# A change to a kernel

A Trainium2 kernel in raw Bass. Each change is traced through the code before it is run; then its result is given, and at the end why.

## The kernel

This version passes the check below. Parts that the changes do not touch are left out, as marked.

~~~python
import math
from contextlib import ExitStack
import concourse.bass as bass
from concourse import mybir
F32 = mybir.dt.float32
F16 = mybir.dt.float16
I32 = mybir.dt.int32
ALU = mybir.AluOpType
ACT = mybir.ActivationFunctionType
AX = mybir.AxisListType
P = 128
EPS = 1e-5
def wait(eng, sem, value):
    if not (isinstance(value, int) and value <= 0):
        eng.wait_ge(sem, value)
def build_layer(nc, x, src, dst, W_l, b_l, W_r, wq, bq, wk, bk, wv, bv, wo, bo,
                Wr, br, W1, b1, W2, b2, gamma, beta, out):
    N, D = x.shape
    E = src.shape[0]
    NE, _, F = W1.shape
    C = D // P
# ... lines 22 to 24 left out
    QT = 4
    QR = QT * P
    NQ = N // QR
    TAIL = N - NQ * QR
    TAILS = [min(P, TAIL - P * s) for s in range(math.ceil(TAIL / P))]
    BN = 2 * P
    NB = math.ceil(N / BN)
    ET = math.ceil(E / P)
    TB = 34
    LAST = ET - (NB - 1) * TB
    NCH = math.ceil(ET / P)
    TCOLS = NB * TB
# ... lines 37 to 42 left out
    WIN = P
    LO = [15 * (k // 2) + 7 * (k % 2) - 60 for k in range(TB)]
# ... lines 45 to 52 left out
    with ExitStack() as ctx:
        def sb(name, shape, dtype=F32):
            return ctx.enter_context(nc.sbuf_tensor(name, shape, dtype))
        def sem(name):
            return ctx.enter_context(nc.semaphore(name))
# ... lines 58 to 67 left out
        bq_c, bq1_c = sb("bq_c", [P, C]), sb("bq1_c", [P, C])
        br_r = sb("br_r", [1, NE])
        ident, ones = sb("ident", [P, P]), sb("ones", [P, P])
        ones_h = sb("ones_h", [P, P], F16)
        iota_f = sb("iota_f", [P, WIN])
        rstd_a, nmr_a = sb("rstd_a", [P, (NQ + 1) * QT]), sb("nmr_a", [P, (NQ + 1) * QT])
        ysum = sb("ysum", [P, C, NB])
        flag = sb("flag", [1, 1], I32)
        cntp = sb("cntp", [P, 1])
        idxb = sb("idxb", [P, TB], I32)
        mv, bst = sb("mv", [P, QT, 2]), sb("bst", [P, QT, 6])
        rstd2, nmr2 = sb("rstd2", [P, QT]), sb("nmr2", [P, QT])
        rc = sb("rc", [P, BN])
        idx = edges[:, 0:TCOLS].bitcast(I32)
        rel = edges[:, TCOLS:2 * TCOLS]
        def mat(n):
            return mats[:, n * C * D:(n + 1) * C * D].rearrange("p (c d) -> p c d", c=C)
        wk_s, wq_s, wv_s, wo_s, wlT, wrT = (mat(n) for n in range(6))
        msgs = ring[:, 0:TB * PARTS * D // 2].bitcast(F16).rearrange("p (k s d) -> p k s d", s=PARTS, d=D)
        oh = ohh[:, :].rearrange("p (k w) -> p k w", w=WIN)
        at = {"yT": 8 * C * BN, "ring": 0}
        def early(n, whole="yT"):
            at[whole] += n
            return (yT if whole == "yT" else ring)[:, at[whole] - n:at[whole]]
        KXW = D + 1
        xin = [early(QT * D).rearrange("p (s d) -> p s d", d=D) for _ in range(2)]
        xnb = [early(QT * KXW).rearrange("p (s d) -> p s d", d=KXW) for _ in range(2)]
        xTb = [early(C * QR).rearrange("p (c t) -> p c t", c=C) for _ in range(2)]
        xp = [early(QT * PARTS * D // 2, "ring").bitcast(F16).rearrange("p (s d) -> p s d", d=PARTS * D) for _ in range(2)]
        xs = early(QT * D, "ring").rearrange("p (s d) -> p s d", d=D)
        kb1 = [early(2 * D) for _ in range(2)]
        ek = [early(2 * D) for _ in range(2)]
        phi = early(QT * D).rearrange("p (s d) -> p s d", d=D)
        kx_s = early(C * KXW).rearrange("p (c d) -> p c d", c=C)
        kxT = early(C * D).rearrange("p (c d) -> p c d", c=C)
        ks_r = early(D)[0:1, :]
        kvT = early(C * P).rearrange("p (c d) -> p c d", c=C)
        inside = [early(TCOLS) for _ in range(2)]
        raw = inside[0][:, 0:NCH * P].bitcast(I32).rearrange("p (c e) -> p c e", e=P)
        rawf = inside[1][:, 0:NCH * P].rearrange("p (c e) -> p c e", e=P)
        offs = early(TCOLS, "ring").bitcast(I32)
# ... lines 109 to 114 stand in the diff
        g_parts = early(PARTS * D // 2, "ring").bitcast(F16)
        g_row = early(GW, "ring")
        g_src = early(1, "ring").bitcast(I32)
        g_dst = early(1, "ring")
        g_dsts = early(P, "ring")
        g_same = early(P, "ring")
        g_before = early(P, "ring")
        g_later = early(P, "ring")
        g_dup, g_pad, g_dup2, g_gap, g_dump = (early(1, "ring") for _ in range(5))
        g_dump_i, g_to = early(1, "ring").bitcast(I32), early(1, "ring").bitcast(I32)
        g_sum = early(GW, "ring")
        g_back = early(GW, "ring")
        g_cnt = early(1, "ring")
        g_mean = early(D, "ring")
        g_out = early(PARTS * D // 2, "ring").bitcast(F16)
        g_node_i, g_node = early(NB, "ring").bitcast(I32), early(NB, "ring")
        g_p, g_ra, g_rb, g_rc = (early(1, "ring") for _ in range(4))
# ... lines 132 to 147 left out
             for t in (mats[:, 2 * C * F:2 * C * F + QT * D], edges[:, NF * D:NF * D + QT * D])]
        b2_b = ohh[:, 0:4 * D].bitcast(F32).rearrange("p (e d) -> p e d", e=2)
        b2a = ohh[:, 4 * D:6 * D].bitcast(F32)
        b2m = ohh[:, 6 * D:8 * D].bitcast(F32)
        y_in = [work[:, u * QT * D:(u + 1) * QT * D].rearrange("p (s d) -> p s d", d=D) for u in range(2)]
        x1_in = [work[:, (2 + u) * QT * D:(3 + u) * QT * D].rearrange("p (s d) -> p s d", d=D) for u in range(2)]
        pa = ctx.enter_context(nc.psum_tensor("pa", [P, 2, 512], F32))
        pc = ctx.enter_context(nc.psum_tensor("pc", [P, 2, 512], F32))
# ... lines 156 to 162 stand in the diff
            xr_loaded xn2_ready xt2_turned xt2_ready q_made eq_made phq_made nrm_made nrm_eps nrm_rec qhat_made
            cnt_max cnt_rec r0_made r0b_made o_made g1_made x1a_made x1_made d_bn d_mv d_rstd d_stats
            y_made yt_turned yt_ready x1_stored y_stored
            route_step route_exp logits_made ysum_made mean_made picked gates_made gates_spread gates_taken
            experts_loaded w2_scaled b2_step b2_made yin_loaded0 yin_loaded1 yb_made xb_made
            h_made h_act o5_made z_made f_bn f_mv f_rstd f_stats zn_made f_scaled fin_made out_stored0 out_stored1
            g_iota g_zeroed g_src_set g_loaded g_row_made g_split g_to_made g_taken g_added g_back_loaded g_mean_made g_mean_stored
            g_replaced g_done g_dsts_made g_turned g_same_made g_summed g_consts g_tests g_dup_made g_dup2_made
# ... lines 171 to 174 left out
        def quad_io(eng, table, tile, q, signal, store):
            if isinstance(q, int) and q == NQ:
# ... lines 177 to 179 left out
            for a, b in pairs:
                (eng.dma_start(b, a) if store else eng.dma_start(a, b)).then_inc(signal, 16)
        def quad_dmas(q, u):
            if isinstance(q, int) and q == NQ:
                return 16 * (NQ // 2 + len(TAILS))
            return (q - u) * 8 + 16
        def block_io(eng, table, tile, d, signal, store):
            t3 = tile.rearrange("p (s d) -> p s d", d=D)
            if isinstance(d, int) and d == NB - 1:
                pairs = [(t3[0:n, t, :], table[d * BN + t * P:d * BN + t * P + n, :]) for t, n in enumerate(TAILS)]
            else:
                pairs = [(t3, table[bass.ds(d * BN, BN), :].rearrange("(s p) d -> p s d", p=P))]
            for a, b in pairs:
# ... lines 193 to 208 stand in the diff
            with eng.Fori(1, (NB - 3) // 2) as i:
                body(2 * i + 1, 1)
                body(2 * i + 2, 0)
            for b in range(NB - 2, NB + 1):
                body(b, b % 2)
        def batch_tiles(b, q):
            k0, k1 = BATCH[q]
            return range(k0, min(k1, LAST) if isinstance(b, int) and b == NB - 1 else k1)
        def batch_gathers(b, q):
            k0, k1 = BATCH[q]
            if isinstance(b, int) and b == NB - 1:
                return 16 * ((k1 - k0) * b + len(batch_tiles(b, q)))
            return 16 * (k1 - k0) * (b + 1)
        def is_int(v, n):
            return isinstance(v, int) and v == n
        def whole(q):
            return [(slice(t, t + 1), n) for t, n in enumerate(TAILS)] if is_int(q, NQ) else [(slice(0, QT), P)]
        minus1 = sb("minus1", [P, 1])
        nv, nh, ny = sb("nv", [P, QT]), sb("nh", [P, QT]), sb("ny", [P, QT])
# ... lines 228 to 231 left out
        W_LOADS = 16 * 13
        NG = math.ceil(NCH / 4)
        def hbank(f):
            return (pa if f % 4 < 2 else pc)[:, f % 2, :]
        def bc(v, n):
            return v.unsqueeze(1).to_broadcast([P, n, v.shape[1]])
        def pair(v):
            return v.rearrange("p (a d) -> p a d", a=2)
        def if_general(eng, program):
            eng.wait_ge(s["flag_set"], 1)
            bad = eng.value_load(flag[0:1, 0:1], min_val=0, max_val=1)
            with eng.If(bad):
                if program:
                    program(eng)
                eng.wait_ge(s["g_done"], 1)
# ... lines 247 to 250 left out
        def general_pool(pool):
            pool.iota(g_dump_i, pattern=[[0, 1]], base=GT * P, channel_multiplier=1).then_inc(s["g_iota"], 1)
            pool.iota(g_node_i, pattern=[[BN, NB]], base=0, channel_multiplier=1).then_inc(s["g_iota"], 1)
            pool.affine_select(out=g_later, in_=ones[:, :], compare_op=ALU.is_gt, fill=0.0, base=0,
                               pattern=[[-1, P]], channel_multiplier=1).then_inc(s["g_iota"], 1)
# ... lines 256 to 258 left out
            with pool.Fori(0, ET) as t:
# ... lines 260 to 267 left out
                pool.indirect_dma_start(out=sum_rows[:, :], out_offset=bass.IndirectOffsetOnAxis(ap=g_to, axis=0),
                                        in_=g_sum, in_offset=None, compute_op=ALU.add).then_inc(s["g_added"], 16)
# ... lines 270 to 282 left out
        def general_pe(pe):
            with pe.Fori(0, ET) as t:
                pe.wait_ge(s["g_dsts_made"], t + 1)
                nc.tensor.transpose(pa[:, 0, 0:P], g_dsts, ident[:, :]).then_inc(s["g_turned"], 1)
                pe.wait_ge(s["g_same_made"], t + 1)
                pe.wait_ge(s["g_row_made"], t + 1)
                nc.tensor.matmul(pa[:, 1, 0:GW], g_same, g_row, start=True, stop=True).then_inc(s["g_summed"], 1)
        def general_dve(dve):
# ... lines 291 to 297 left out
            with dve.Fori(0, ET) as t:
                V.tensor_tensor(g_dst, rel[:, bass.ds(t, 1)], offs[:, bass.ds(t, 1)], ALU.add)
                V.tensor_copy(g_src, idx[:, bass.ds(t, 1)]).then_inc(s["g_src_set"], 1)
# ... lines 301 to 303 left out
                V.tensor_scalar(g_same, pa[:, 0, 0:P], g_dst, None, ALU.is_equal).then_inc(s["g_same_made"], 1)
# ... lines 305 to 310 left out
                V.tensor_tensor(g_gap, g_dump, g_dst, ALU.subtract).then_inc(s["g_tests"], 1)
                dve.wait_ge(s["g_tests"], t + 1)
                V.tensor_reduce(g_dup, g_before, AX.X, ALU.max).then_inc(s["g_dup_made"], 1)
# ... lines 314 to 319 left out
                V.tensor_copy(g_sum, pa[:, 1, 0:GW]).then_inc(s["g_taken"], 1)
                dve.wait_ge(s["g_added"], 16 * t + 16)
            with dve.Fori(0, GT) as t:
# ... lines 323 to 327 left out
                V.tensor_scalar(g_mean, g_back[:, 0:D], g_cnt, None, ALU.mult).then_inc(s["g_mean_made"], 1)
                dve.wait_ge(s["g_mean_made"], t + 1)
                for n in range(PARTS):
# ... lines 331 to 333 left out
                    if n < PARTS - 1:
                        V.tensor_tensor(g_mean, g_mean, part, ALU.subtract).then_inc(s["g_split"], 1)
# ... lines 336 to 344 left out
            V.tensor_scalar(idx3[:, :, TILE_B], g_node, float(P), N - 1.0, ALU.add, ALU.min)
            V.tensor_scalar(idx3[:, :, TILE_C], g_node, float(P), N - 1.0, ALU.add, ALU.min)
            V.tensor_scalar(g_ra, g_p, P - 1.0, None, ALU.is_lt)
            V.tensor_scalar(g_rc, g_p, P - 1.0, BN - LO[TILE_C], ALU.is_equal, ALU.mult)
            V.tensor_scalar(g_rb, g_p, 2.0, None, ALU.add).then_inc(s["g_index"], 1)
            dve.wait_ge(s["g_index"], 2)
            V.tensor_scalar(g_rc, g_rc, -1.0, None, ALU.add)
            V.tensor_tensor(g_rb, g_rb, g_ra, ALU.mult).then_inc(s["g_index"], 1)
            dve.wait_ge(s["g_index"], 3)
            V.tensor_scalar(g_rb, g_rb, -1.0, None, ALU.add).then_inc(s["g_index"], 1)
            dve.wait_ge(s["g_index"], 4)
            for tile, v in ((TILE_A, g_p), (TILE_B, g_rb), (TILE_C, g_rc)):
                ins = V.tensor_copy(rel3[:, :, tile], v.to_broadcast([P, NB]))
# ... lines 358 to 361 left out
        def _(sp):
            def edge_list(lst):
                full, rest = (NCH - 1) * P, ET - (NCH - 1) * P
                sp.dma_start(raw[:, 0:NCH - 1, :], lst[0:full * P].rearrange("(c p e) -> p c e", p=P, e=P))\
                    .then_inc(s["raw_loaded"], 16)
                sp.dma_start(raw[0:rest - 1, NCH - 1, :], lst[full * P:(ET - 1) * P].rearrange("(p e) -> p e", e=P))\
                    .then_inc(s["raw_loaded"], 16)
                sp.dma_start(raw[rest - 1:rest, NCH - 1, 0:E - (ET - 1) * P],
                             lst[(ET - 1) * P:E].rearrange("(a e) -> a e", a=1)).then_inc(s["raw_loaded"], 16)
            quad_io(sp, x, xin[0], 0, s["x_loaded0"], False)
            quad_io(sp, x, xin[1], 1, s["x_loaded1"], False)
            sp.wait_ge(s["raw_padded"], 1)
            edge_list(dst)
            def stage1(q, u):
                sp.wait_ge(s["xn_ready"], q + 1)
                if not (isinstance(q, int) and q + 2 > NQ):
# ... lines 378 to 387 stand in the diff
                    block_io(sp, x, xr, 0, s["xr_loaded"], False)
                    return
                d = b - 1
                sp.wait_ge(s["r0_made"], d + 1)
                if not is_int(b, NB):
                    block_io(sp, x, xr, b, s["xr_loaded"], False)
                sp.wait_ge(s["x1_made"], d + 1)
                block_io(sp, x1_rows, x1, d, s["x1_stored"], True)
                sp.wait_ge(s["y_made"], d + 1)
                block_io(sp, y_rows, yr, d, s["y_stored"], True)
            over_blocks(sp, stage3)
            sp.wait_ge(s["picked"], 1)
            for n in range(2):
                e = sp.value_load(pick[0:1, n:n + 1], min_val=0, max_val=NE - 1)
                sp.dma_start(W1_s[:, n, :, :], W1[bass.ds(e, 1), :, :].rearrange("a (c p) f -> p (a c) f", p=P))\
                    .then_inc(s["experts_loaded"], 16)
                sp.dma_start(W2_r[:, n * FC:(n + 1) * FC, :],
                             W2[bass.ds(e, 1), :, :].rearrange("a (c p) d -> p (a c) d", p=P))\
                    .then_inc(s["experts_loaded"], 16)
                sp.dma_start(b1_c[:, n, :], b1[bass.ds(e, 1), :].rearrange("a (c p) -> p (a c)", p=P),
                             allow_slow_non_contiguous=True)\
                    .then_inc(s["experts_loaded"], 16)
                sp.dma_start(b2_b[:, n, :], b2[bass.ds(e, 1), :].rearrange("a d -> (a d)").partition_broadcast(P))\
                    .then_inc(s["experts_loaded"], 16)
            sp.wait_ge(s["x1_stored"], block_dmas(NB - 1))
            sp.wait_ge(s["y_stored"], block_dmas(NB - 1))
            def stage5(q, u):
                if is_int(q, 0):
                    for v in range(2):
                        quad_io(sp, y_rows, y_in[v], v, s[f"yin_loaded{v}"], False)
                        quad_io(sp, x1_rows, x1_in[v], v, s[f"yin_loaded{v}"], False)
                sp.wait_ge(s["fin_made"], q + 1)
                quad_io(sp, out, x1_in[u], q, s[f"out_stored{u}"], True)
                if not (isinstance(q, int) and q + 2 > NQ):
                    quad_io(sp, y_rows, y_in[u], q + 2, s[f"yin_loaded{u}"], False)
                    sp.wait_ge(s[f"out_stored{u}"], quad_dmas(q, u))
                    quad_io(sp, x1_rows, x1_in[u], q + 2, s[f"yin_loaded{u}"], False)
            over_quads(sp, stage5)
            for u in range(2):
                sp.wait_ge(s[f"out_stored{u}"], quad_dmas(NQ - 1 + (u == 0), u))
# ... lines 428 to 435 stand in the diff
                               pattern=[[-1, P]], channel_multiplier=1).then_inc(s["ident_set"], 1)
            for t, m in ((wq_s, wq), (wv_s, wv), (wo_s, wo), (wraw[0], W_l), (wraw[1], W_r), (Wr_s, Wr)):
                pool.dma_start(t[:, :, :], m.rearrange("(c p) n -> p c n", p=P)).then_inc(s["w_loaded"], 16)
            for t, v in ((bl_b, b_l), (bo_b, bo), (gamma_b, gamma), (beta_b, beta)):
                pool.dma_start(t[:, :], v.partition_broadcast(P)).then_inc(s["w_loaded"], 16)
            for t, v in ((bv_r, bv), (br_r, br)):
# ... lines 442 to 447 stand in the diff
                pool.sem_inc(s["quad_started"], 1)
                for v, n in whole(q):
                    ins = pool.tensor_scalar(xs[0:n, v, :], xnb[u][0:n, v, 0:D], XS, None, ALU.mult)
                ins.then_inc(s["xs_made"], 1)
                pool.wait_ge(s["xs_made"], q + 1)
                pool.wait_ge(s["hi_made"], q + 1)
# ... lines 454 to 460 stand in the diff
            def stage3(b, u):
                if is_int(b, NB):
                    return
                for q in range(NBT):
                    if not batch_tiles(b, q):
                        continue
                    pool.wait_ge(s["idx_ready"], NBT * b + q + 1)
                    wait(pool, s["batch_used"], NBT * (b - 1) + q + 1)
# ... lines 469 to 475 left out
            def stage5(q, u):
                tail = is_int(q, NQ)
# ... lines 478 to 481 left out
                pool.tensor_tensor(y_in[u][:, 0:n, :], y_in[u][:, 0:n, :],
                                   b2m[:, :].unsqueeze(1).to_broadcast([P, n, D]), ALU.add).then_inc(s["yb_made"], 1)
                pool.tensor_tensor(x1_in[u][:, 0:n, :], x1_in[u][:, 0:n, :],
                                   beta_b[:, :].unsqueeze(1).to_broadcast([P, n, D]), ALU.add)\
                    .then_inc(s["xb_made"], 1)
            over_quads(pool, stage5)
        @block.scalar
        def _(act):
            def exp_keys(q, u):
                for pr in range(1 if is_int(q, NQ) else 2):
                    act.wait_ge(s["kb_made"], 2 * q + pr + 1)
                    nc.scalar.activation(ek[pr], kb1[pr], ACT.Exp, bias=minus1[:, :]).then_inc(s["ek_made"], 1)
            def normalise(q, u):
                tiles = list(enumerate(TAILS)) if is_int(q, NQ) else [(t, P) for t in range(QT)]
                act.wait_ge(s["p1_stats"], q + 1)
                if not (isinstance(q, int) and q < 2):
                    act.wait_ge(s["lo_made"], q - 1)
# ... lines 499 to 503 left out
                ins.then_inc(s["xn_ready"], 1)
                act.wait_ge(s["xn_ready"], q + 1)
# ... lines 506 to 509 left out
                ins.then_inc(s["hi_made"], 1)
            def take_turned(q, u):
                act.wait_ge(s["xt_turned"], q + 1)
                w = TAIL if is_int(q, NQ) else QR
                nc.scalar.activation(xTb[u][:, :, 0:w], pd[:, 0:2, 0:w], ACT.Copy).then_inc(s["xt_made"], 1)
            def stage1(q, u):
                exp_keys(q, u)
                if not is_int(q, NQ):
                    take_turned(q + 1, 1 - u)
                if not (isinstance(q, int) and q + 2 > NQ):
                    normalise(q + 2, u)
# ... lines 521 to 530 stand in the diff
                    return
                if not is_int(b, 0):
                    act.wait_ge(s[f"gathered{q}"], batch_gathers(b - 1, q))
                nc.scalar.activation(idxb[:, ks[0]:ks[-1] + 1], idx[:, bass.ds(b * TB + ks[0], len(ks))], ACT.Copy)\
                    .then_inc(s["idx_ready"], 1)
            if_general(act, None)
            act.wait_ge(s["raw_taken"], 2 * math.ceil(NCH / 4))
            for q in range(NBT):
                indices(0, q)
            def stage3(b, u):
# ... lines 541 to 545 left out
                tail = is_int(d, NB - 1)
                rows = list(enumerate(TAILS)) if tail else [(0, P), (1, P)]
                more = not (isinstance(b, int) and b + 1 >= NB)
                act.wait_ge(s["xr_loaded"], block_dmas(d))
                wait(act, s["r0_made"], d)
# ... lines 551 to 556 left out
                w = TAIL if tail else BN
                nc.scalar.activation(pair(xT2)[:, :, 0:w], pair(pd[:, 0, :])[:, :, 0:w], ACT.Copy)\
# ... lines 559 to 563 left out
                wait(act, s["qhat_made"], d)
                wait(act, s["o_made"], d)
# ... lines 566 to 576 left out
                wait(act, s["y_stored"], 16 * d)
                wait(act, s["yt_turned"], d)
# ... lines 579 to 602 left out
            nc.scalar.activation(rt[:, R_G, 1:2], rt[:, R_M, 2:3], ACT.Exp).then_inc(s["route_exp"], 1)
            def hidden(q, u):
                w = TAIL if is_int(q, NQ) else QR
                wait(act, s["o5_made"], 2 * q - 2)
# ... lines 607 to 612 left out
            def stage5(q, u):
# ... lines 614 to 616 left out
                for t, n in (enumerate(TAILS) if is_int(q, NQ) else [(t, P) for t in range(QT)]):
# ... lines 618 to 620 left out
            over_quads(act, stage5)
        @block.tensor
        def _(pe):
            mm = nc.tensor.matmul
            def add_keys(q, u):
                tiles = list(enumerate(TAILS)) if is_int(q, NQ) else [(t, P) for t in range(QT)]
                for t, n in tiles:
                    if t % 2 == 0:
                        pe.wait_ge(s["phi_made"], 2 * q + t // 2 + 1)
                    for c in range(C):
                        ins = mm(pc[:, c, 0:KXW], phi[0:n, t, c * P:(c + 1) * P], xnb[u][0:n, t, :],
                                 start=is_int(q, 0) and t == 0, stop=is_int(q, NQ) and t == len(TAILS) - 1)
                ins.then_inc(s["kx_done"], 1)
            def stage1(q, u):
                tiles = list(enumerate(TAILS)) if is_int(q, NQ) else [(t, P) for t in range(QT)]
                pe.wait_ge(s["xn_ready"], q + 1)
                for t, n in tiles:
                    for c in range(C):
                        ins = nc.tensor.transpose(pd[:, c, t * P:t * P + n], xnb[u][0:n, t, c * P:(c + 1) * P],
                                                  ident[0:n, 0:n])
                ins.then_inc(s["xt_turned"], 1)
                if not is_int(q, 0):
                    add_keys(q - 1, 1 - u)
                else:
                    pe.wait_ge(s["wk_loaded"], 32)
                pe.wait_ge(s["xt_made"], q + 1)
                for pr in range(len(tiles) // 2):
                    for t, n in tiles[2 * pr:2 * pr + 2]:
                        for c in range(C):
# ... lines 650 to 678 stand in the diff
                for fc in range(C):
                    nc.tensor.transpose(pd[:, 0, fc * D + c * P:fc * D + (c + 1) * P],
                                        kx_s[:, c, fc * P:(fc + 1) * P], ident[:, :])
                ins = nc.tensor.transpose(pd[0:1, 1, c * P:(c + 1) * P], kx_s[:, c, D:D + 1], ident[:, :])
            ins.then_inc(s["kxT_made"], 1)
            pe.wait_ge(s["kxT_taken"], 1)
            for c in range(C):
                o = pd[:, 2, c * P:(c + 1) * P]
                for fc in range(C):
                    mm(o, wv_s[:, fc, c * P:(c + 1) * P], kxT[:, fc, c * P:(c + 1) * P], start=fc == 0, stop=False)
                ins = mm(o, bv_r[0:1, c * P:(c + 1) * P], ks_r[0:1, c * P:(c + 1) * P], start=False, stop=True)
            ins.then_inc(s["kv_made"], 1)
            pe.wait_ge(s["kv_taken"], 1)
            for c in range(C):
                ins = mm(pd[:, 3, c * D:(c + 1) * D], kvT[:, c, :], wo_s[:, c, :], start=True, stop=True)
# ... lines 694 to 696 left out
            def turn_xn(d):
                pe.wait_ge(s["xn2_ready"], d + 1)
                wait(pe, s["nrm_eps"], d)
                for h in range(2):
                    n = TAILS[h] if is_int(d, NB - 1) else P
                    for c in range(C):
                        ins = nc.tensor.transpose(pd[:, 0, c * BN + h * P:c * BN + h * P + n],
                                                  xn2[0:n, h * D + c * P:h * D + (c + 1) * P], ident[0:n, 0:n])
                ins.then_inc(s["xt2_turned"], 1)
            def queries(d):
                pe.wait_ge(s["xt2_ready"], d + 1)
                wait(pe, s["yt_ready"], d)
                for o in range(C):
                    for c in range(C):
                        ins = mm(pd[:, 1, o * BN:(o + 1) * BN], wq_s[:, c, o * P:(o + 1) * P],
                                 xT2[:, c * BN:(c + 1) * BN], start=c == 0, stop=c == C - 1)
# ... lines 713 to 719 left out
            def products(d):
                pe.wait_ge(s["agg_taken"], d + 1)
                pe.wait_ge(s["qhat_made"], d + 1)
                wait(pe, s["x1_made"], d)
# ... lines 724 to 742 left out
            def stage3(b, u):
# ... lines 744 to 748 left out
                for q in range(NBT):
                    ks = batch_tiles(b, q)
                    for k in ks:
# ... lines 752 to 762 left out
                        for db, c0, c1, o0 in parts:
                            v = (u + db) % 2
                            first = (db == 1 and LO[k - 1] + WIN <= BN) or (is_int(b, 0) and k == 0)
                            if db == 1 and first:
                                wait(pe, s["agg_taken"], b)
# ... lines 768 to 786 left out
            mm(pd[:, 1, 0:2], ones[0:1, :], gates[0:1, :], start=True, stop=True).then_inc(s["gates_spread"], 1)
            def hidden(q, u):
                w = TAIL if is_int(q, NQ) else QR
                for f in range(NF):
                    wait(pe, s["h_act"], NF * q + f - 3)
                    e, fc = divmod(f, FC)
                    for c in range(C):
# ... lines 794 to 799 left out
                        ins = mm(o, W1_s[:, e, c, fc * P:(fc + 1) * P], rhs, start=c == 0, stop=c == C - 1)
# ... lines 801 to 803 left out
            def stage5(q, u):
                if not is_int(q, NQ):
# ... lines 806 to 810 left out
                wait(pe, s["z_made"], 2 * q - 2)
                tiles = list(enumerate(TAILS)) if is_int(q, NQ) else [(t, P) for t in range(QT)]
                for t, n in tiles:
                    for f in range(NF):
                        ins = mm(pd[0:n, 2 * u + t // 2, (t % 2) * D:(t % 2 + 1) * D], hT[u][:, f, t * P:t * P + n],
# ... lines 816 to 818 left out
            over_quads(pe, stage5)
        @block.vector
        def _(dve):
            V = nc.vector
            V.memset(minus1[:, :], -1.0)
# ... lines 824 to 826 left out
            V.memset(mask, 0.0)
            V.memset(rel[:, NCH * P:TCOLS], -1.0)
            V.memset(idx[:, NCH * P:TCOLS], 0)
            for u in range(2):
                V.memset(xnb[u][:, :, D:KXW], 1.0)
            V.memset(ones[:, :], 1.0).then_inc(s["mask_step"], 1)
            dve.wait_ge(s["mask_step"], 1)
            for h in range(P // HD):
# ... lines 835 to 844 stand in the diff
                    ins = V.bn_stats(bst[0:n, t, :], v)
                ins.then_inc(s[bn], 1)
                dve.wait_ge(s[bn], value)
                dve.sem_inc(s["stats_read"], 1)
                for t, (v, n) in enumerate(tiles):
                    ins = V.bn_aggr(mv[0:n, t, :], bst[0:n, t, :])
                ins.then_inc(s[m], 1)
                dve.wait_ge(s[m], value)
                k = len(tiles)
                v, h, ys, yi = nv[:, 0:k], nh[:, 0:k], rs, ny[:, 0:k]
# ... lines 855 to 859 left out
                then(V.tensor_scalar(v, mv[:, 0:k, 1], EPS, None, ALU.add))
                then(V.tensor_scalar(h.bitcast(I32), v.bitcast(I32), 1, None, ALU.logical_shift_right))
                then(V.tensor_scalar(yi.bitcast(I32), h.bitcast(I32), -1.0, float(0x5F3759DF), ALU.mult, ALU.add))
                for n in range(NEWTON):
                    then(V.tensor_tensor(h, yi, yi, ALU.mult))
                    then(V.scalar_tensor_tensor(out=h, in0=h, scalar=-0.5, in1=v, op0=ALU.mult, op1=ALU.mult))
                    then(V.scalar_tensor_tensor(out=ys if n == NEWTON - 1 else yi, in0=h, scalar=1.5, in1=yi,
                                                op0=ALU.add, op1=ALU.mult))
                V.scalar_tensor_tensor(out=nm, in0=mv[:, 0:k, 0], scalar=-1.0, in1=rs, op0=ALU.mult, op1=ALU.mult)\
                    .then_inc(s[done], 1)
            def keys(q):
                np_ = 1 if is_int(q, NQ) else 2
                wait(dve, s["phi_made"], 2 * q)
                for pr in range(np_):
# ... lines 874 to 879 stand in the diff
            def quad_stats(q, u):
                tiles = list(enumerate(TAILS)) if is_int(q, NQ) else [(t, P) for t in range(QT)]
                dve.wait_ge(s[f"x_loaded{u}"], quad_dmas(q, u))
# ... lines 883 to 925 stand in the diff
            for c in range(C):
                V.tensor_scalar(KS_s[:, c, :], mask, kx_s[:, c, D:D + 1], None, ALU.mult)
            dve.wait_ge(s["kxT_made"], 1)
            V.tensor_copy(kxT, pair(pd[:, 0, :]))
            V.tensor_copy(ks_r, pd[0:1, 1, 0:D]).then_inc(s["kxT_taken"], 1)
            dve.wait_ge(s["kv_made"], 1)
            V.tensor_tensor(kvT, pair(pd[:, 2, 0:C * P]), bc(mask, 2), ALU.mult).then_inc(s["kv_taken"], 1)
            dve.wait_ge(s["m_made"], 1)
            V.tensor_copy(M_s[:, :, :], pair(pd[:, 3, :])).then_inc(s["m_taken"], 1)
            if_general(dve, general_dve)
            dve.wait_ge(s["iota_float"], 1)
            dve.wait_ge(s["raw_taken"], 2 * NG)
            dve.wait_ge(s["p1_stats"], NQ + 1)
            def one_hots(b, q):
# ... lines 940 to 942 left out
                wait(dve, s["batch_used"], NBT * b + q - NBT // 2 + 1)
                m, slot = len(ks), ks[0] % SLOTS
                where = rel[:, bass.ds(b * TB + ks[0], m)].unsqueeze(2).to_broadcast([P, m, WIN])
                V.tensor_tensor(oh[:, slot:slot + m, :], bc(iota_f[:, :], m), where, ALU.is_equal)\
                    .then_inc(s["oh_ready"], 1)
            def stage3(b, u):
# ... lines 949 to 952 left out
                edges_left = not is_int(b, NB)
# ... lines 954 to 961 left out
                wait(dve, s["x1a_made"], d)
                V.tensor_tensor(r0, xr, xn2, ALU.add).then_inc(s["r0_made"], 1)
                dve.wait_ge(s["r0_made"], d + 1)
                V.tensor_tensor(pair(r0), pair(r0), bc(bo_b[:, :], 2), ALU.add).then_inc(s["r0b_made"], 1)
                dve.wait_ge(s["agg_done"], d + 1)
                wait(dve, s["o_made"], d)
                wait(dve, s["x1_made"], d)
                wait(dve, s["agg_taken"], d)
                V.tensor_scalar(rc[:, :], pc[:, 1 - u, 0:BN], 1.0, XS, ALU.max, ALU.mult).then_inc(s["cnt_max"], 1)
# ... lines 971 to 976 left out
                V.tensor_scalar(qb, pd[:, 0, :], 1e-6, None, ALU.add).then_inc(s["nrm_eps"], 1)
# ... lines 978 to 980 left out
                V.tensor_tensor(pq, pq, qb, ALU.mult).then_inc(s["qhat_made"], 1)
# ... lines 982 to 985 left out
                V.tensor_tensor(pair(aggS), pd[:, 2:4, 0:D], bc(bl_b[:, :], 2), ALU.add).then_inc(s["g1_made"], 1)
# ... lines 987 to 991 left out
                wait(dve, s["x1_stored"], 16 * d)
                wait(dve, s["y_made"], d)
                V.tensor_tensor(pair(x1), pair(aggS), pd[:, 2:4, D:2 * D], ALU.add).then_inc(s["x1_made"], 1)
# ... lines 995 to 999 left out
            dve.wait_ge(s["yt_ready"], NB)
            V.tensor_reduce(ysr[:, :], ysum[:, :, :], AX.X, ALU.add).then_inc(s["ysum_made"], 1)
            dve.wait_ge(s["ysum_made"], 1)
            V.tensor_scalar(mean_c[:, :], ysr[:, :], 1.0 / N, None, ALU.mult).then_inc(s["mean_made"], 1)
# ... lines 1004 to 1042 left out
            V.tensor_tensor(gates[:, 1:2], gates[:, 0:1], row(R_G, 1, 1), ALU.mult).then_inc(s["gates_made"], 1)
# ... lines 1044 to 1047 left out
            for e in range(2):
                V.tensor_scalar(W2_s[:, e * FC:(e + 1) * FC, :], W2_r[:, e * FC:(e + 1) * FC, :], gate_b[:, e:e + 1],
                                None, ALU.mult).then_inc(s["w2_scaled"], 1)
            V.tensor_scalar(b2a, b2_b[:, 0, :], gate_b[:, 0:1], None, ALU.mult).then_inc(s["b2_step"], 1)
            dve.wait_ge(s["b2_step"], 1)
            V.scalar_tensor_tensor(out=b2m, in0=b2_b[:, 1, :], scalar=gate_b[:, 1:2], in1=b2a, op0=ALU.mult,
                                   op1=ALU.add).then_inc(s["b2_made"], 1)
# ... lines 1055 to 1064 left out
            def stage5(q, u):
                tiles = list(enumerate(TAILS)) if is_int(q, NQ) else [(t, P) for t in range(QT)]
                dve.wait_ge(s["yb_made"], q + 1)
                wait(dve, s["fin_made"], q - 1)
                for pr in range(len(tiles) // 2):
                    dve.wait_ge(s["o5_made"], 2 * q + pr + 1)
                    V.tensor_tensor(z[u][:, 2 * pr:2 * pr + 2, :], pair(pd[:, 2 * u + pr, :]),
                                    y_in[u][:, 2 * pr:2 * pr + 2, :], ALU.add).then_inc(s["z_made"], 1)
                dve.wait_ge(s["z_made"], 2 * q + len(tiles) // 2)
                if not is_int(q, 0):
                    wait(dve, s["zn_made"], q)
# ... lines 1076 to 1098 left out
~~~

## The check

Each version is built for the chip and then run in the instruction-level simulator with its race detector on. The run must end, and the outputs must be finite and agree with the reference within bounds. A version can fail by a data race, a semaphore race, a deadlock, NaN or inf, wrong values, a read of memory that it has not written, or a refusal by the build. The simulator fills memory that was never written with NaN and refuses most reads of bytes that still belong to an earlier tile.

## Change 1, to the kernel above

~~~diff
--- before.py
+++ after.py
@@ -109,6 +109,7 @@
         b1k_b = early(D)
         bv_r = early(D)[0:1, :]
         mask = early(P)
+        warm = early(1)
         iota_i = early(WIN).bitcast(I32)
         zeros = early(GW, "ring")
         wraw = [early(C * D).rearrange("p (c d) -> p c d", c=C) for _ in range(2)]
@@ -156,7 +157,7 @@
         pd = ctx.enter_context(nc.psum_tensor("pd", [P, 4, 512], F32))
         names = """stats_read batch_started iota_set iota_float mask_step wk_loaded consts_set ident_set raw_padded raw_loaded raw_float raw_turned raw_taken
             flag_a flag_b flag_sum flag_added flag_set w_loaded wlr_turned wlr_taken bias1_set
-            x_loaded0 x_loaded1 p1_bn p1_mv p1_rstd p1_stats quad_started xs_made hi_made lo_made xn_ready xn_stored0 xn_stored1 xt_turned xt_made
+            x_loaded0 x_loaded1 p1_bn p1_mv p1_rstd p1_stats exp_ready quad_started xs_made hi_made lo_made xn_ready xn_stored0 xn_stored1 xt_turned xt_made
             k_made kb_made ek_made phi_made kx_done kx_taken kxT_made kxT_taken kv_made kv_taken m_made m_taken
             idx_ready gathered0 gathered1 gathered2 gathered3 gathered4 gathered5
             gathered6 gathered7 oh_ready batch_used agg_done agg_taken
@@ -193,16 +194,19 @@
                 (eng.dma_start(b, a) if store else eng.dma_start(a, b)).then_inc(signal, 16)
         def block_dmas(d):
             return 16 * (d + len(TAILS)) if isinstance(d, int) and d == NB - 1 else 16 * (d + 1)
-        def over_quads(eng, body, between=None):
-            body(0, 0)
-            body(1, 1)
-            if between:
-                between()
-            with eng.Fori(1, NQ // 2 - 1) as i:
+        def over_quads(eng, body, peeled=2, after=None):
+            def single(q):
+                body(q, q % 2)
+                if after:
+                    after(q)
+            for q in range(peeled):
+                single(q)
+            with eng.Fori(peeled // 2, NQ // 2 - 1) as i:
                 body(2 * i, 0)
                 body(2 * i + 1, 1)
             for q in range(NQ - 2, NQ + 1):
-                body(q, q % 2)
+                single(q)
+        LISTS = 6
         def over_blocks(eng, body):
             for b in range(3):
                 body(b, b % 2)
@@ -378,10 +382,11 @@
                     quad_io(sp, x, xin[u], q + 2, s[f"x_loaded{u}"], False)
                 sp.wait_ge(s["lo_made"], q + 1)
                 quad_io(sp, xn_table, xp[u], q, s[f"xn_stored{u}"], True)
-            def src_list():
-                sp.wait_ge(s["raw_padded"], 2)
-                edge_list(src)
-            over_quads(sp, stage1, src_list)
+            def lists(q):
+                if q == 1:
+                    sp.wait_ge(s["raw_padded"], 2)
+                    edge_list(src)
+            over_quads(sp, stage1, LISTS, lists)
             if_general(sp, general_sp)
             def stage3(b, u):
                 if is_int(b, 0):
@@ -428,8 +433,6 @@
         @block.gpsimd
         def _(pool):
             pool.iota(iota_i, pattern=[[1, WIN]], base=0, channel_multiplier=0).then_inc(s["iota_set"], 1)
-            pool.iota(offs[:, :], pattern=[[BN, NB], [15, TB // 2], [7, 2]], base=LO[0], channel_multiplier=0)\
-                .then_inc(s["iota_set"], 1)
             pool.memset(ident[:, :], 0.0).then_inc(s["ident_set"], 1)
             pool.wait_ge(s["ident_set"], 1)
             pool.affine_select(out=ident[:, :], in_=ident[:, :], compare_op=ALU.not_equal, fill=1.0, base=0,
@@ -442,6 +445,8 @@
                 pool.dma_start(t[:, :], v.rearrange("(a n) -> a n", a=1)).then_inc(s["w_loaded"], 16)
             pool.dma_start(bq_c[:, :], bq.rearrange("(c p) -> p c", p=P), allow_slow_non_contiguous=True)\
                 .then_inc(s["w_loaded"], 16)
+            pool.iota(offs[:, :], pattern=[[BN, NB], [15, TB // 2], [7, 2]], base=LO[0], channel_multiplier=0)\
+                .then_inc(s["iota_set"], 1)
             def stage1(q, u):
                 pool.wait_ge(s["xn_ready"], q + 1)
                 wait(pool, s["lo_made"], q)
@@ -454,7 +459,7 @@
                 for v, n in whole(q):
                     ins = pool.tensor_tensor(xp[u][0:n, v, D:2 * D], xs[0:n, v, :], xp[u][0:n, v, 0:D], ALU.subtract)
                 ins.then_inc(s["lo_made"], 1)
-            over_quads(pool, stage1)
+            over_quads(pool, stage1, LISTS)
             pool.wait_ge(s["xn_stored0"], quad_dmas(NQ, 0))
             pool.wait_ge(s["xn_stored1"], quad_dmas(NQ - 1, 1))
             if_general(pool, general_pool)
@@ -521,10 +526,11 @@
             act.dma_start(wk_s[:, :, :], wk.rearrange("(c p) n -> p c n", p=P)).then_inc(s["wk_loaded"], 16)
             act.dma_start(b1k_b[:, :], bk.partition_broadcast(P)).then_inc(s["wk_loaded"], 16)
             act.wait_ge(s["consts_set"], 1)
+            nc.scalar.activation(warm, minus1[:, :], ACT.Exp).then_inc(s["exp_ready"], 1)
             normalise(0, 0)
+            take_turned(0, 0)
             normalise(1, 1)
-            take_turned(0, 0)
-            over_quads(act, stage1)
+            over_quads(act, stage1, LISTS)
             def indices(b, q):
                 ks = batch_tiles(b, q)
                 if not ks:
@@ -650,29 +656,33 @@
                             ins = mm(pd[0:n, 2 + pr, (t % 2) * D:(t % 2 + 1) * D], xTb[u][:, c, t * P:t * P + n],
                                      wk_s[:, c, :], start=c == 0, stop=c == C - 1)
                     ins.then_inc(s["k_made"], 1)
-            def turn_lists():
-                for n in range(2):
-                    pe.wait_ge(s["raw_float"], n + 1)
-                    for g in range(NG):
-                        wait(pe, s["raw_taken"], NG * n + g - 1)
-                        for c in range(4 * g, min(4 * g + 4, NCH)):
-                            ins = nc.tensor.transpose(pa[:, g % 2, (c % 4) * P:(c % 4 + 1) * P], rawf[:, c, :],
-                                                      ident[:, :])
-                        ins.then_inc(s["raw_turned"], 1)
-                pe.wait_ge(s["raw_taken"], 2 * NG)
-                pe.wait_ge(s["w_loaded"], W_LOADS)
-                for n in range(2):
-                    for o in range(C):
-                        for c in range(C):
-                            ins = nc.tensor.transpose(pa[:, n, c * D + o * P:c * D + (o + 1) * P],
-                                                      wraw[n][:, o, c * P:(c + 1) * P], ident[:, :])
-                ins.then_inc(s["wlr_turned"], 1)
-                pe.wait_ge(s["flag_sum"], 1)
-                pe.wait_ge(s["wlr_taken"], 1)
-                mm(pa[0:1, 0, 0:1], cntp[:, 0:1], ones[:, 0:1], start=True, stop=True).then_inc(s["flag_added"], 1)
+            def turn_list(n, groups):
+                pe.wait_ge(s["raw_float"], n + 1)
+                for g in groups:
+                    wait(pe, s["raw_taken"], NG * n + g - 1)
+                    for c in range(4 * g, min(4 * g + 4, NCH)):
+                        ins = nc.tensor.transpose(pa[:, g % 2, (c % 4) * P:(c % 4 + 1) * P], rawf[:, c, :],
+                                                  ident[:, :])
+                    ins.then_inc(s["raw_turned"], 1)
+            def lists(q):
+                if 1 <= q <= 4:
+                    turn_list((q - 1) // 2, range(NG // 2) if q % 2 else range(NG // 2, NG))
+                if q == 5:
+                    pe.wait_ge(s["raw_taken"], 2 * NG)
+                    pe.wait_ge(s["w_loaded"], W_LOADS)
+                    for n in range(2):
+                        for o in range(C):
+                            for c in range(C):
+                                ins = nc.tensor.transpose(pa[:, n, c * D + o * P:c * D + (o + 1) * P],
+                                                          wraw[n][:, o, c * P:(c + 1) * P], ident[:, :])
+                    ins.then_inc(s["wlr_turned"], 1)
+                if q == NQ:
+                    pe.wait_ge(s["flag_sum"], 1)
+                    pe.wait_ge(s["wlr_taken"], 1)
+                    mm(pa[0:1, 0, 0:1], cntp[:, 0:1], ones[:, 0:1], start=True, stop=True).then_inc(s["flag_added"], 1)
             pe.wait_ge(s["ident_set"], 2)
             pe.wait_ge(s["consts_set"], 1)
-            over_quads(pe, stage1, turn_lists)
+            over_quads(pe, stage1, LISTS, lists)
             add_keys(NQ, 0)
             pe.wait_ge(s["kx_taken"], 1)
             for c in range(C):
@@ -835,10 +845,6 @@
                 ins = V.memset(mask[h * HD:(h + 1) * HD, h * HD:(h + 1) * HD], 1.0)
             ins.then_inc(s["consts_set"], 1)
             V.memset(raw[:, NCH - 1, :], -(1 << 20)).then_inc(s["raw_padded"], 1)
-            dve.wait_ge(s["iota_set"], 2)
-            V.tensor_copy(iota_f[:, :], iota_i).then_inc(s["iota_float"], 1)
-            dve.wait_ge(s["wk_loaded"], 32)
-            V.tensor_scalar(b1k_b[:, :], b1k_b[:, :], 1.0, None, ALU.add).then_inc(s["bias1_set"], 1)
             def row_stats(tiles, bn, m, r, done, value, rs, nm):
                 wait(dve, s[done], value - 1)
                 for t, (v, n) in enumerate(tiles):
@@ -874,6 +880,7 @@
                     dve.wait_ge(s["k_made"], 2 * q + pr + 1)
                     V.tensor_tensor(pair(kb1[pr]), pair(pd[:, 2 + pr, :]), bc(b1k_b[:, :], 2), ALU.add)\
                         .then_inc(s["kb_made"], 1)
+                for pr in range(np_):
                     dve.wait_ge(s["ek_made"], 2 * q + pr + 1)
                     V.scalar_tensor_tensor(out=phi[:, 2 * pr:2 * pr + 2, :], in0=pair(ek[pr]), scalar=1.0,
                                            in1=pair(kb1[pr]), op0=ALU.min, op1=ALU.max).then_inc(s["phi_made"], 1)
@@ -883,43 +890,61 @@
                 row_stats([(xin[u][0:n, t, :], n) for t, n in tiles], "p1_bn", "p1_mv", "p1_rstd", "p1_stats", q + 1,
                           rstd_a[:, bass.ds(q * QT, len(tiles))], nmr_a[:, bass.ds(q * QT, len(tiles))])
             def stage1(q, u):
-                keys(q)
                 if not (isinstance(q, int) and q + 2 > NQ):
                     quad_stats(q + 2, u)
-            def take_lists():
-                for n in range(2):
-                    dve.wait_ge(s["raw_loaded"], 48 * (n + 1))
-                    V.tensor_copy(rawf, raw).then_inc(s["raw_float"], 1)
+                if is_int(q, 0):
+                    dve.wait_ge(s["bias1_set"], 1)
+                keys(q)
+            def float_list(n):
+                dve.wait_ge(s["raw_loaded"], 48 * (n + 1))
+                V.tensor_copy(rawf, raw).then_inc(s["raw_float"], 1)
+                if n == 0:
+                    dve.wait_ge(s["raw_float"], 1)
+                    V.memset(raw[:, NCH - 1, :], 0).then_inc(s["raw_padded"], 1)
+            def take_list(n, groups):
+                if n == 0:
+                    dve.wait_ge(s["iota_set"], 2)
+                for g in groups:
+                    w = min(4, NCH - 4 * g) * P
+                    cols = slice(4 * g * P, 4 * g * P + w)
+                    dve.wait_ge(s["raw_turned"], NG * n + g + 1)
                     if n == 0:
-                        dve.wait_ge(s["raw_float"], 1)
-                        V.memset(raw[:, NCH - 1, :], 0).then_inc(s["raw_padded"], 1)
-                    for g in range(NG):
-                        w = min(4, NCH - 4 * g) * P
-                        cols = slice(4 * g * P, 4 * g * P + w)
-                        dve.wait_ge(s["raw_turned"], NG * n + g + 1)
-                        if n == 0:
-                            ins = V.tensor_tensor(rel[:, cols], pa[:, g % 2, 0:w], offs[:, cols], ALU.subtract)
-                        else:
-                            ins = V.tensor_copy(idx[:, cols], pa[:, g % 2, 0:w])
-                        ins.then_inc(s["raw_taken"], 1)
-                dve.wait_ge(s["wlr_turned"], 1)
-                V.tensor_copy(wlT[:, :, :], pair(pa[:, 0, :]))
-                V.tensor_copy(wrT[:, :, :], pair(pa[:, 1, :])).then_inc(s["wlr_taken"], 1)
-                dve.wait_ge(s["raw_taken"], 2 * NG)
-                V.tensor_scalar(bq1_c[:, :], bq_c[:, :], 1.0, None, ALU.add)
-                dve.wait_ge(s["raw_float"], 2)
-                V.tensor_scalar(inside[0], rel, 0.0, None, ALU.is_ge).then_inc(s["flag_a"], 1)
-                dve.wait_ge(s["flag_a"], 1)
-                V.scalar_tensor_tensor(out=inside[1], in0=rel, scalar=WIN - 1.0, in1=inside[0], op0=ALU.is_le,
-                                       op1=ALU.mult).then_inc(s["flag_b"], 1)
-                dve.wait_ge(s["flag_b"], 1)
-                V.tensor_reduce(cntp[:, :], inside[1], AX.X, ALU.add).then_inc(s["flag_sum"], 1)
-                dve.wait_ge(s["flag_added"], 1)
-                V.tensor_scalar(flag[:, :], pa[0:1, 0, 0:1], float(E), None, ALU.is_lt).then_inc(s["flag_set"], 1)
+                        ins = V.tensor_tensor(rel[:, cols], pa[:, g % 2, 0:w], offs[:, cols], ALU.subtract)
+                    else:
+                        ins = V.tensor_copy(idx[:, cols], pa[:, g % 2, 0:w])
+                    ins.then_inc(s["raw_taken"], 1)
+            def lists(q):
+                if q == 0:
+                    float_list(0)
+                if 1 <= q <= 4:
+                    take_list((q - 1) // 2, range(NG // 2) if q % 2 else range(NG // 2, NG))
+                if q == 2:
+                    float_list(1)
+                if q == 5:
+                    dve.wait_ge(s["wlr_turned"], 1)
+                    V.tensor_copy(wlT[:, :, :], pair(pa[:, 0, :]))
+                    V.tensor_copy(wrT[:, :, :], pair(pa[:, 1, :])).then_inc(s["wlr_taken"], 1)
+                    V.tensor_scalar(bq1_c[:, :], bq_c[:, :], 1.0, None, ALU.add)
+                if q == NQ - 2:
+                    dve.wait_ge(s["raw_taken"], 2 * NG)
+                    dve.wait_ge(s["raw_float"], 2)
+                    V.tensor_scalar(inside[0], rel, 0.0, None, ALU.is_ge).then_inc(s["flag_a"], 1)
+                    dve.wait_ge(s["flag_a"], 1)
+                    V.scalar_tensor_tensor(out=inside[1], in0=rel, scalar=WIN - 1.0, in1=inside[0], op0=ALU.is_le,
+                                           op1=ALU.mult).then_inc(s["flag_b"], 1)
+                if q == NQ - 1:
+                    dve.wait_ge(s["flag_b"], 1)
+                    V.tensor_reduce(cntp[:, :], inside[1], AX.X, ALU.add).then_inc(s["flag_sum"], 1)
+                if q == NQ:
+                    dve.wait_ge(s["flag_added"], 1)
+                    V.tensor_scalar(flag[:, :], pa[0:1, 0, 0:1], float(E), None, ALU.is_lt).then_inc(s["flag_set"], 1)
             quad_stats(0, 0)
             quad_stats(1, 1)
-            dve.wait_ge(s["bias1_set"], 1)
-            over_quads(dve, stage1, take_lists)
+            dve.wait_ge(s["iota_set"], 1)
+            V.tensor_copy(iota_f[:, :], iota_i).then_inc(s["iota_float"], 1)
+            dve.wait_ge(s["wk_loaded"], 32)
+            V.tensor_scalar(b1k_b[:, :], b1k_b[:, :], 1.0, None, ALU.add).then_inc(s["bias1_set"], 1)
+            over_quads(dve, stage1, LISTS, lists)
             dve.wait_ge(s["kx_done"], NQ + 1)
             V.tensor_copy(kx_s, pc[:, :, 0:KXW]).then_inc(s["kx_taken"], 1)
             dve.wait_ge(s["kx_taken"], 1)
~~~

### Trace

**Step 1. The diff, hunk by hunk.**
- `warm = early(1)`: one fp32 column in `yT`; `iota_i` and `wraw` shift by 4 bytes.
- `names`: new semaphore `exp_ready`.
- `over_quads(eng, body, peeled=2, after=None)`: peels `peeled` quads and calls `after(q)` on peeled and final quads. `LISTS = 6`.
- SP: the src list loads after quad 1.
- Pool: the `offs` iota moves behind the weight DMAs; stage 1 peels 6.
- ACT: a warm Exp is added; `take_turned(0, 0)` goes ahead of `normalise(1, 1)`.
- PE: `turn_lists` is spread over q = 1..5 and NQ (pa banks 0, 1).
- DVE: iota and bias work moves after the first two quad statistics; `keys` splits into two loops; `quad_stats(q + 2)` precedes `keys(q)`; `take_lists` is spread over q = 0..5, NQ-2, NQ-1, NQ.

**Step 2. Does every quad run once?** With `peeled=6`, singles are 0..5. `Fori(3, NQ // 2 - 1)` gives 6,7 up to NQ-4,NQ-3 for even NQ, then NQ-2, NQ-1, NQ. Stage 5 keeps `peeled=2`, so its sequence stays 0, 1, loop from 1. Quads 2..5 now carry integers: `quad_dmas(4,0)` = 48, the count the register form gives. N is not printed; NQ must be even and at least 10, and the old loop already needed evenness.

**Step 3. Is `warm` legal and in bounds?** It reads `minus1`, which the first DVE memset writes; ACT waits `consts_set`, raised by a later DVE memset. `warm` is fp32 [P,1] in SBUF, legal for ScalarE. No printed line reads it. Later ACT instructions raise `xn_ready`, on which ACT itself waits, long before stage 3 reuses `yT`. The size of `yT` is left out; the growth is 4 bytes and the shifted views stay element-aligned.

**Step 4. `iota_set`.** The first increment is now followed by ident work and DMA issues, then the `offs` iota. DVE waits 1 before copying `iota_i`, and `take_list(0, ...)` waits 2 before reading `offs`. Both increments are Pool instructions in the same program order as before, so value 1 is `iota_i`'s. Closed by `dve.wait_ge(s["iota_set"], 2)` inside `take_list`.

**Step 5. Startup.** DVE runs `quad_stats(0)`, `quad_stats(1)`, needing only the two SP loads. ACT `normalise(0)` raises `xn_ready` 1; PE `stage1(0)` transposes and raises `xt_turned` 1; ACT takes it (`xt_made` 1), then normalises quad 1. PE `stage1(0)` needs nothing from quad 1, so the swap blocks nothing. `b1k_b` is loaded under `wk_loaded` 32, incremented by one with `bias1_set`, and that is awaited ahead of `keys(0)`.

**Step 6. Can `quad_stats(q+2)` ahead of `keys(q)` form a cycle?** At q=0 DVE needs quad 2 in `xin[0]`. SP issues it after `xn_ready` 1, which is normalise(0). In the middle, q=6 needs quad 8, loaded after `xn_ready` 7, from ACT stage1(4). SP first passes `lo_made` 6, from Pool's quad 5, which needs normalise(5) in ACT stage1(3). None of these depends on `keys(6)`. At q=NQ-2 the tail is measured; later quads skip. No cycle.

**Step 7. The split `keys` loops.** The first loop writes `kb1[0]`, `kb1[1]` after `k_made` 2q+1, 2q+2; ACT fills separate `ek[0]`, `ek[1]`; the second loop waits `ek_made` 2q+1, 2q+2. Could `phi` be overwritten while PE still reads quad q-1? PE's `add_keys(q - 1, 1 - u)` precedes the key matmuls of q, and matmuls complete in program order, as the Trainium skill's TensorE page states; DVE has waited `k_made`. Could `ek` be overwritten early? ACT waits `kb_made`, issued after `wait(dve, s["phi_made"], 2 * q)`. Could PE rewrite pd banks 2 and 3 under the DVE reads? `add_keys(q)` in PE stage1(q+1) waits both `phi_made` first. For the tail, np_=1 keeps both counts consistent.

**Step 8. `raw`, `rawf` and the two lists.** DVE lists(0): `raw_loaded` 48, copy, `raw_float` 1, wait, pad, `raw_padded` 2. SP after stage1(1) waits 2 and loads src. SP stage1(1) needs xn_ready 2 and lo_made 2; DVE stage1(0) needs only quad 2 from SP, so neither holds the other. DVE lists(2) takes the second half of dst, waiting `raw_turned` NG, and only then runs `float_list(1)`, so `rawf` is rewritten after PE finished reading it. The order of the two `if` lines closes this.

**Step 9. pa banks.** For list 0, g=2 waits `raw_taken` 1: group 0 has left bank 0. g=3 waits 2. For list 1, g=0 waits only NG-1, and with odd NG group NG-1 of list 0 also sat in bank 0. Does that collide? PE first waits `raw_float` 2, which DVE raises after the last take of list 0 in its strict FIFO. That covers the bank for either parity. The split at NG//2 covers 0..NG-1 on both engines with the same ranges.

**Step 10. Do the PE and DVE list pieces meet?** PE lists(1) follows PE stage1(1), whose `k_made` lets DVE `keys(1)` finish given ACT exp_keys(1). ACT reaches that after normalise(2), whose inputs are stats of quad 2 and `lo_made` 1; its further waits are left out. Any wait on `add_keys(0)` would be met inside PE stage1(1), before lists(1). DVE then reaches lists(1) and the groups alternate. q=2 to 4 repeat this. PE lists(3) needs `raw_float` 2 from DVE lists(2), earlier in DVE order. At q=5 PE needs `raw_taken` 2*NG from DVE lists(4), then `wlr_turned`; DVE lists(5) copies. `bq_c` is read behind `wlr_turned`, which PE raises after `w_loaded` reached W_LOADS.

**Step 11. The flag.** At NQ-2, `inside[0]` overwrites `raw` after `raw_float` 2; `inside[1]` overwrites `rawf` after all takes, hence all transposes. `flag_b` is awaited at NQ-1 before the reduce. At NQ, PE waits `flag_sum` and `wlr_taken`, so pa bank 0 is drained, and its matmul raises `flag_added`. PE does this after `k_made` of the tail, so DVE `keys(NQ)` can complete; `add_keys(NQ)` comes afterwards and DVE lists(NQ) does not wait for it. No cycle.

**Step 12. Later consumers.** `if_general` waits `flag_set`; ACT waits `raw_taken` for all groups; the one-hots wait `iota_float` and `raw_taken`. `offs` lies in the ring that gathers reuse, but gathers follow `idx_ready`, itself after all takes.

**Step 13. Weighing.** No unordered access, cycle or count mismatch appears. The riskiest new access is the rewrite of `rawf` and bank 0 at the list boundary, closed by `dve.wait_ge(s["raw_turned"], NG * n + g + 1)` before `float_list(1)` and by PE's `raw_float` wait. What remains is the unprinted `yT` size, NQ and part of `normalise`. The forecast is a pass.

Verdict before the run: it passes the check (chance of passing: 87 in 100).

### Result

The version passed the check.

## Why change 1 passed

A near version failed with a data race:

~~~text
RaceCondition: Single-core race (core 0)
WRITE(ny) without proper synchronization with prior op WRITE(ny) which is Activation instruction #3, but this WRITE is only synchronized with Activation instructions through #0.
Prior Instruction I-1543 : ACT Activation wait:S[consts_set]>=1 out=[dt.float32@ny_set:[[4, 128], [1, 1]]] in=[dt.float32@minus1_set:[[1, 128], [1, 1]], 0, 1, 0] func=ActivationFunctionType.Exp  update:S[exp_ready]++1
[cut]
~~~

From that version to this one:

~~~diff
--- before.py
+++ after.py
@@ -110,4 +110,5 @@
         bv_r = early(D)[0:1, :]
         mask = early(P)
+        warm = early(1)
         iota_i = early(WIN).bitcast(I32)
         zeros = early(GW, "ring")
@@ -526,5 +527,5 @@
             act.dma_start(b1k_b[:, :], bk.partition_broadcast(P)).then_inc(s["wk_loaded"], 16)
             act.wait_ge(s["consts_set"], 1)
-            nc.scalar.activation(ny[:, 0:1], minus1[:, :], ACT.Exp).then_inc(s["exp_ready"], 1)
+            nc.scalar.activation(warm, minus1[:, :], ACT.Exp).then_inc(s["exp_ready"], 1)
             normalise(0, 0)
             take_turned(0, 0)
~~~

The weakest place is the new Exp that ACT issues before `normalise(0, 0)`. It waits only for `consts_set` and raises `exp_ready`, which no printed line awaits, so its output must be bytes that no other engine writes at that time.

In the near version the output was `ny[:, 0:1]`. `ny` is DVE scratch: `row_stats` sets `yi = ny[:, 0:k]` and writes `yi` in the integer first guess and the Newton steps, beginning with `quad_stats(0, 0)`. The message names the prior write as the Exp, with `wait:S[consts_set]>=1` and output `ny_set`, and says the other write is "only synchronized with Activation instructions through #0". The cut message does not name that writer; it is likely the first DVE write of `yi`.

Here `warm = early(1)` gives the Exp its own column of `yT`, and `nc.scalar.activation(warm, minus1[:, :], ACT.Exp)` is the only other printed line that uses that name, so no printed DVE write meets it. `minus1` is set before `consts_set`.

The deciding rule, from the message: two engines' writes to the same bytes need an order. The Trainium skill agrees that engines run in parallel and are ordered only by semaphores.

On a chip. No chip run of this version is shown, and a pass in the simulator leaves that open.

The trace in hindsight. The forecast was right. Step 3 decided it, but only in part: it checked the Exp's operand, its wait on `consts_set`, that no printed line reads `warm`, and the later reuse of `yT`; it did not ask whether another engine writes the output bytes concurrently, which is what the near version broke. Steps 6 to 11 closed the list interleaving, and the counts come out right: `quad_dmas(4,0)` = 4*8+16 = 48 (step 2), and list 1's first group waits NG-1 plus `raw_float` 2 (step 9). The pass settles, for this simulator and these shapes, the doubts on the size of `yT`, NQ and the unprinted part of `normalise`, left open in steps 2, 3, 10 and 13.

To carry over. When a change adds an early instruction on one engine whose result is discarded, check that its output bytes are not scratch that another engine writes with no semaphore between them; a discarded result still counts as a write.
